# A change to a kernel

A Trainium2 kernel in raw Bass. Each change is traced through the code before it is run; then its result is given, and at the end why.

## The inputs

From the reference program:

~~~python
kernel_name = 'mk_adaln_d1_jaxref_r4_60af2d'
~~~

The reference program's inputs, by name, type and shape:

~~~text
L0_attn_x: float32 [4, 2048, 256]
L0_attn_Wq: float32 [256, 256]
L0_attn_Wk: float32 [256, 256]
L0_attn_Wv: float32 [256, 256]
L0_attn_Wo: float32 [256, 256]
L0_attn_bo: float32 [256]
L0_attn_proj: float32 [16, 64, 16]
L0_ffn_router_prob: float32 [4, 512, 4]
L0_ffn_norm_w: float32 [256]
L0_ffn_norm_b: float32 [256]
L0_ffn_q_w: float32 [256, 256]
L0_ffn_q_b: float32 [256]
L0_ffn_k_w: float32 [256, 256]
L0_ffn_k_b: float32 [256]
L0_ffn_v_w: float32 [256, 256]
L0_ffn_v_b: float32 [256]
L0_ffn_o_w: float32 [256, 256]
L0_ffn_o_b: float32 [256]
L0_c: float32 [4, 256]
L0_wmod: float32 [256, 1536]
~~~

## The kernel

This version passes the check below. Parts that the changes do not touch are left out, as marked.

~~~python
from contextlib import ExitStack
import concourse.bass as bass
from concourse import mybir
F32 = mybir.dt.float32
F32R = mybir.dt.float32r
ALU = mybir.AluOpType
ACT = mybir.ActivationFunctionType
AX = mybir.AxisListType
P = 128
CH = 512
TPC = CH // P
PARTS = ((0, 0), (0, 1), (1, 0))
# ... lines 13 to 30 left out
def adaln_block(nc, x, Wq, Wk, Wv, Wo, bo, proj, norm_w, norm_b, q_w, q_b, k_w, k_b, v_w, v_b, o_w, o_b,
                cond, wmod, out):
    B, T, D = x.shape
    NH, NM, DK = proj.shape
    H2N, EXPERTS = 8, 4
    DH = D // H2N
    KD = D // P
    NT, NC = T // P, T // CH
    GR = NH * NM // P
    assert NC == EXPERTS and NT == NC * TPC and KD == 2 and GR == 8
    PHI = 1.0 / NM ** 0.5
    QS = 1.0 / DK ** 0.5
    SCALE = float(D) ** -0.5
# ... lines 44 to 52 left out
    NU = len(units)
    KT = T // P
    STEPS = KT // 2
    MAXU = TPC * NC
    SLOTS = len(stages) * STEPS
    QS6, KS6, PSUMS = 6, 6, 4
# ... lines 59 to 64 stand in the diff
    stream += [(u, i, kc) for u in range(1, NU) for i in range(TPC) for kc in range(NC)]
    last_of = {u: p for p, (u, _, _) in enumerate(stream)}
# ... lines 67 to 69 left out
    k_scr = nc.dram_tensor("k_scr", (2, D, T), F32, kind="Internal").ap()
    q_scr = nc.dram_tensor("q_scr", (2, D, T), F32, kind="Internal").ap()
    one_scr = nc.dram_tensor("one_scr", (KS6, T), F32, kind="Internal").ap()
    with ExitStack() as ctx:
        def sb(name, shape, dt=F32, stack=ctx):
            return stack.enter_context(nc.sbuf_tensor(name, shape, dt))
        def sem(name):
            return ctx.enter_context(nc.semaphore(name))
        X = sb("X", [P, NT, D])
# ... lines 79 to 81 left out
        WoG, BOG = sb("WoG", [P, KD, D]), sb("BOG", [P, D])
        W2T = sb("W2T", [P, KD, 3 * D])
        OWT = sb("OWT", [P, KD, D])
        OWG = sb("OWG", [P, KD, D])
        PB = sb("PB", [P, 2, 2, CH], F32R)
        MODB = sb("MODB", [P, B, 4, D])
        MODC = sb("MODC", [P, 2, KD, B])
        BO, VB, OB = sb("BO", [P, D]), sb("VB", [P, D]), sb("OB", [P, D])
        COLS = sb("COLS", [P, 4, KD])
        COLM = sb("COLM", [P, 2, 2])
        QBS = sb("QBS", [P, KD])
        ident = sb("ident", [P, P])
# ... lines 94 to 108 left out
        GS = sb("GS", [P, 2, 2, D], stack=s0)
        s0.close()
        s1 = ExitStack()
        QOP = sb("QOP", [97, QS6, CH], F32R, stack=s1)
        KOP = sb("KOP", [97, KS6, T], F32R, stack=s1)
# ... lines 114 to 122 left out
        N2 = sb("N2", [P, 2, 2 * NH], stack=s2)
        QKT = sb("QKT", [P, 2, 4, P], F32R, stack=s2)
        MXK, MXQ = sb("MXK", [P, NH], stack=s2), sb("MXQ", [P, NH], stack=s2)
# ... lines 126 to 137 left out
        PR = sb("PR", [P, 2, 2, 2, CH], stack=s5)
        TS0 = sb("TS0", [P, 2, 2, CH], stack=s5)
# ... lines 140 to 147 stand in the diff
        MXT = sb("MXT", [P, 2, 32])
        s3 = ExitStack()
        NUM = sb("NUM", [P, NC + 1, CH], stack=s3)
        s3.close()
        DENS = sb("DENS", [P, CH])
        KVS = DENS[:].rearrange("p (a j n) -> p a j n", a=2, j=2)
        NUMS = sb("NUMS", [P, 2, CH])
# ... lines 155 to 161 stand in the diff
        def out_ps(e):
            if e == 0:
                return bank(2, 2)
            return bank(0) if e == 1 else bank(1)[:, (0 if e == 2 else 4 * width[2]):][:, 0:TPC * width[e]]
        names = """w_in c_in vec_in pj_in id0 id_ok nb0 mh_ok mk0
                   wT wT_sb pT pT_sb sig sc_ok mod mod_sb setup_ok
# ... lines 168 to 176 stand in the diff
        shift = [S[f"shift{i}"] for i in range(QS6)]
        block = ctx.enter_context(nc.Block())
# ... lines 179 to 184 left out
        def blocks(s):
            n0 = 3 * s + (1 if s > slot_of[0] else 0)
            return [(n0 + t, t) for t in ((0, 1, 2, 3) if expert[s] == 0 else (0, 1, 2))]
        def max_bank(p):
            return p % 3 if p >= INSIDE else 4 + p % 4
        def exps(b, p, n, w, q):
            return 2 * ((NU * b + first_of[p]) * STEPS + n * len(stages[p]) + w) + q + 1
        def score_bank(p, n, w, q):
            return 3 + (exps(0, p, n, w, q) - 1) % 3
        def sums(k):
# ... lines 195 to 202 stand in the diff
        def wait_all(eng, *waits):
            for s_, value in waits:
                eng.wait_ge(s_, value)
        @block.sync
        def _(sp):
            for w, src in enumerate((Wq, Wk, Wv, Wo, q_w, k_w, v_w, o_w)):
                sp.dma_start(WN[:, w], src.rearrange("(e p) d -> p e d", p=P)).then_inc(S["w_in"], 16)
            sp.dma_start(WM[:], wmod.rearrange("(k p) n -> p k n", p=P)).then_inc(S["c_in"], 16)
# ... lines 211 to 213 left out
            for dst, src in ((BO, bo), (VB, v_b), (OB, o_b)):
                sp.dma_start(dst[:], src.rearrange("(a n) -> a n", a=1).broadcast_to([P, D])).then_inc(S["vec_in"], 16)
# ... lines 216 to 218 left out
            sp.wait_ge(S["nb0"], 1)
            for h in range(NH):
                r, c = h % 2 * NM, (h // 8 * 4 + h % 4) * DK
                sp.dma_start(PN[r:r + NM, h // 2, c:c + DK], proj[h]).then_inc(S["pj_in"], 16)
            sp.wait_ge(S["one_set"], 1)
            for i in range(KS6):
                sp.dma_start(one_scr[i:i + 1, :].rearrange("o (p n) -> (o p) n", n=DH), ones[0:T // DH, :]
                             ).then_inc(S["one_st"], 16)
            sp.wait_ge(S["one_st"], 16 * KS6)
# ... lines 228 to 232 left out
            def load_q(b, u):
                h, c = units[u]
                for r, half in ((0, 0), (32, 1), (64, 0)):
                    sp.dma_start(QOP[r:r + DH, u % QS6].bitcast(F32),
                                 q_scr[half, h * DH:(h + 1) * DH, c * CH:(c + 1) * CH]).then_inc(q_in[u % QS6], 16)
            def batch(b, last):
                for s in range(NC):
                    e = expert[s]
# ... lines 241 to 254 stand in the diff
                def load_k(h):
                    for r, half in ((0, 0), (32, 0), (64, 1)):
# ... lines 257 to 271 stand in the diff
                    for u in (2 * p + 1, 2 * p + 2):
                        if u < NU:
                            load_shift(u)
                    if p < len(stages) - 1:
                        wait_all(sp, (S["sc_b"], exps(b, p, STEPS - 1, len(stage) - 1, 1)))
# ... lines 277 to 282 left out
                for k, e in enumerate(results):
                    s = slot_of[e]
                    sp.wait_ge(S["fin"], NC * b + k + 1)
                    sp.dma_start(ov[:, bass.ds(b * NC + e, 1)].rearrange("p o t d -> p (o t) d"),
                                 X[:, slot(s)]).then_inc(st[s], 16)
                    if k > 0 and not last:
                        wait_all(sp, (st[slot_of[results[k - 1]]], 16 * (b + 1)))
# ... lines 290 to 298 left out
        def _(pool):
# ... lines 300 to 314 left out
            def low_h(b, t):
                n = b * NT + t
                wait_all(pool, (S["hT"], KD * (n + 1)), (S["hT_hi"], KD * (n + 1)))
                g.tensor_tensor(HTR[:, 1], HT[:], HTR[:, 0].bitcast(F32), ALU.subtract).then_inc(S["hT_lo"], 1)
            def first_norm(b, t, par, at):
                n = b * NT + t
                if at >= 2:
                    wait_all(pool, (S["xT"], n - 1))
                if at == 0 and b > 0:
                    wait_all(pool, (S["pv"], SLOTS * b))
                wait_all(pool, (S["rstd1"], n + 1))
                g.tensor_scalar(XH[:, par], X[:, t], MV1[:, par, 0:1], RSTD1[:, par:par + 1], ALU.subtract, ALU.mult
                                ).then_inc(S["xh"], 1)
            def norms(b, t, par):
                wait_all(pool, (S["sq"], b * NT + t + 1))
                sq = SQ[:].rearrange("p (h d) -> p h d", d=DK)
                for i, w in enumerate((8, 4, 2)):
                    g.tensor_tensor(sq[:, :, 0:w], sq[:, :, 0:w], sq[:, :, w:2 * w], ALU.add).then_inc(S["n2_half"], 1)
# ... lines 333 to 337 left out
            def prelude(b):
                rsqrt_tile(b, 0, 0)
                first_norm(b, 0, 0, 0)
# ... lines 341 to 346 stand in the diff
                low_h(b, 0)
                norms(b, 0, 0)
                low_h(b, 1)
            def batch(b):
                def rsqrt(cols, ready, signal, n):
                    wait_all(pool, (S[ready], n))
# ... lines 353 to 373 stand in the diff
                        s = it - 1
                        for op, m, ready, signal in ((ALU.mult, 2, "h2a", "h2m"), (ALU.add, 1, "h2m", "h2")):
                            wait_all(pool, (S[ready], (NC if ready == "h2a" else NC - 1) * b + s + 1))
                            g.tensor_tensor(Hh[:, slot(s)], Hh[:, slot(s)],
                                            MODB[:, bass.ds(b, 1), m, :].broadcast_to([P, TPC, D]), op
                                            ).then_inc(S[signal], 1)
                    if it < NC:
# ... lines 381 to 389 stand in the diff
                        own_g(g.tensor_tensor(Hh[:, slot(s), 0:m], Hh[:, slot(s), 0:m], OB[:, 0:m]
                                              .rearrange("p (o d) -> p o d", o=1).broadcast_to([P, TPC, m]), ALU.add))
                    elif step == 1:
# ... lines 393 to 405 stand in the diff
                    pair = PR[:, k % 2, 0:len(stage)]
                    g.tensor_tensor(sums(k)[:, 0:len(stage)], pair[:, :, 0], pair[:, :, 1], ALU.add
# ... lines 408 to 422 left out
        def _(act):
# ... lines 424 to 427 left out
            def modulated(b, t, at):
                n = b * NT + t
                waits = [(S["xT"], n + 1)]
                if at >= 1:
                    waits.append((S["qkv"], n))
                wait_all(act, *waits)
                for k in range(KD):
                    a.activation(HT[:, k], bank(5)[:, D + k * P:D + (k + 1) * P], ACT.Identity,
                                 bias=MODC[:, 0, k, bass.ds(b, 1)], scale=MODC[:, 1, k, bass.ds(b, 1)]
                                 ).then_inc(S["hT"], 1)
                    a.activation(HTR[:, 0, k], bank(5)[:, D + k * P:D + (k + 1) * P], ACT.Identity,
                                 bias=MODC[:, 0, k, bass.ds(b, 1)], scale=MODC[:, 1, k, bass.ds(b, 1)]
                                 ).then_inc(S["hT_hi"], 1)
            def project(b, t, at):
                n = b * NT + t
                act.wait_ge(S["qk"], n + 1)
                if at >= 1:
                    act.wait_ge(S["qkT"], n)
                a.activation(QK[:], bank(4), ACT.Copy).then_inc(S["qk_sb"], 1)
# ... lines 447 to 452 left out
            def transposed(b, t, at):
# ... lines 454 to 457 left out
                a.activation(QKT[:, 0].rearrange("p a n -> p (a n)"), bank(4), ACT.Copy).then_inc(S["qkT_sb"], 1)
            def values_out(b, t, par, at):
# ... lines 460 to 463 left out
                a.activation(V1[:, par], bank(5)[:, 0:D], ACT.Copy).then_inc(S["v_sb"], 1)
            def query_features(b, t, half):
                wait_all(act, (S["eqt"], 2 * (b * NT + t) + half + 1))
                a.activation(PHIQ[:, half * 4:half * 4 + 4, bass.ds(t * P, P)],
                             bank(6).rearrange("p (g n) -> p g n", g=4), ACT.Copy, bias=FAVOR_EPS * PHI,
                             scale=PHI).then_inc(S["phiq"], 1)
            def prelude(b):
# ... lines 471 to 475 left out
                modulated(b, 1, 1)
# ... lines 477 to 500 stand in the diff
                for it in range(NC + 3):
                    if it < NC:
# ... lines 503 to 506 left out
                        a.activation(DENS[:], bank(6), ACT.Copy).then_inc(S["den_sb"], 1)
                        for j in range(2):
# ... lines 509 to 511 left out
                            a.activation(NUMS[:, j], bank(4 + j), ACT.Copy).then_inc(S["num_sb"], 1)
# ... lines 513 to 515 left out
                        for i2 in range(2):
                            half = slice(2 * i2, 2 * i2 + 2)
                            src = R[:, half].rearrange("p i j q (h o) -> p (i j q h) o", o=1)
                            a.activation(RB[:, half].rearrange("p i j (g d) -> p (i j g) d", d=DK),
# ... lines 520 to 537 stand in the diff
                        for k in range(KD if e == 0 else 1):
                            weight, bias = ((COLM[:, e - 2, 0:1], COLM[:, e - 2, 1:2]) if e >= 2 else
                                            (COLS[:, 0, k:k + 1], COLS[:, 1, k:k + 1]))
                            a.activation(XNT[:, k], bank(k), ACT.Identity, bias=bias, scale=weight
                                         ).then_inc(S["xn_sb"], 1)
                def upper_rows(p):
# ... lines 544 to 547 left out
                    a.activation(CS[0:rows, 0], PS[2 * DH:2 * DH + rows, 6, :], ACT.Copy).then_inc(S["cs_up"], 1)
                    act.wait_ge(S["den2"], SLOTS // 2 * b + STEPS // 2 * (p + 1))
# ... lines 550 to 557 stand in the diff
                    for w in range(len(stages[p])):
                        for q in range(2):
                            act.wait_ge(S["sc_b"], exps(b, p, n, w, q))
                            a.activation(PR[:, k % 2, w, q], bank(score_bank(p, n, w, q)), ACT.Exp
# ... lines 562 to 577 left out
        def _(dve):
# ... lines 579 to 583 left out
            own(v.tensor_tensor(SC[:], SC[:], CT[:], ALU.mult))
            for k in range(KD):
# ... lines 586 to 592 stand in the diff
                    src = bank(w).rearrange("p (k n) -> p k n", k=KD)
# ... lines 594 to 606 left out
                v.tensor_scalar(dst[:, :, o * D:(o + 1) * D], bank(w).rearrange("p (k n) -> p k n", k=KD), s, None,
                                ALU.mult).then_inc(S["wT_sb"], 1)
# ... lines 609 to 622 left out
            for b in range(B):
# ... lines 624 to 626 left out
                gate, t0, t1 = MODB[:, b, 0:4:3], GS[:, 0], GS[:, 1]
# ... lines 628 to 653 left out
            def stats_of(b, t, par):
                if t >= 2:
                    dve.wait_ge(S["xh"], b * NT + t - 1)
                return mark(v.bn_stats(STAT1[:, par], X[:, t]))
# ... lines 658 to 666 left out
            def low_qk(b, t):
                n = b * NT + t
                dve.wait_ge(S["qkT_sb"], n + 1)
                v.tensor_tensor(QKT[:, 1].rearrange("p a n -> p (a n)"), bank(4),
                                QKT[:, 0].bitcast(F32).rearrange("p a n -> p (a n)"), ALU.subtract
                                ).then_inc(S["qkT_lo"], 1)
            def heads(ap):
                return ap.rearrange("p (h m) -> p h m", m=NM)
            def largest(src, mx, ready, n):
                dve.wait_ge(ready, n + 1)
                return mark(v.tensor_reduce(mx[:], heads(src), AX.X, ALU.max))
            def with_norm(mx, n2, n, counted):
                dve.wait_ge(S["n2"], n + 1)
                dve.wait_ge(S["dve_own"], counted)
                return mark(v.scalar_tensor_tensor(mx[:], n2, 0.5, mx[:], ALU.mult, ALU.add))
            def shifted(src, mx, dst, counted, signal):
                dve.wait_ge(S["dve_own"], counted)
                v.tensor_tensor(heads(dst), heads(src),
                                mx[:].rearrange("p (h o) -> p h o", o=1).broadcast_to([P, NH, NM]),
                                ALU.subtract).then_inc(signal, 1)
            def batch(b):
                def tile(t, par, at):
                    n = b * NT + t
                    more = at < NT - 3
# ... lines 691 to 710 stand in the diff
                over_tiles(tile)
# ... lines 712 to 723 left out
                def maxima(p0, p1):
                    for p in range(p0, min(p1, NU * MAXU)):
                        u, i, kc = stream[p]
                        dve.wait_ge(S["am"], NU * MAXU * b + p + 1)
                        v.tensor_reduce(MXP[:, u % 2, i, kc:kc + 1], bank(max_bank(p)), AX.X, ALU.max
# ... lines 729 to 738 stand in the diff
                    if it < NC:
# ... lines 740 to 747 left out
                    if 1 <= it <= NC:
                        dve.wait_ge(S["rstd2"], g)
# ... lines 750 to 754 left out
                        v_ins.then_inc(S["h2a"], 1)
                    if it < NC:
                        if it > 0:
                            dve.wait_ge(S["yps"], 2 * g)
                        for i2 in range(2):
                            half = slice(i2 * 2 * P, (i2 + 1) * 2 * P)
                            dve.wait_ge(S["rT"], 2 * g + i2 + 1)
# ... lines 762 to 764 left out
                    if 2 <= it < NC + 2:
                        dve.wait_ge(S["rstd3"], g - 1)
                        if it > 2:
                            dve.wait_ge(S["x2T"], g - 2)
                        for i in range(TPC):
                            t = (it - 2) * TPC + i
                            m = D if expert[it - 2] == 0 else P
                            centred(X2[:, i, 0:m], Hh[:, t, 0:m], t).then_inc(S["x2"], 1)
# ... lines 773 to 780 stand in the diff
                            t = expert[it - 3] * TPC + 2 * i2
                            v.tensor_tensor(V2[:, t:t + 2], bank(i2).rearrange("p (t d) -> p t d", t=2),
                                            VB[:].rearrange("p (o d) -> p o d", o=1).broadcast_to([P, 2, D]), ALU.add
                                            ).then_inc(S["v2_sb"], 1)
                    if it == NC:
                        dve.wait_ge(S["h2a"], g)
# ... lines 787 to 791 left out
                    if it < NC:
                        if it == 0:
                            dve.wait_ge(S["xb"], NT * (b + 1))
                        for i2 in range(2):
                            dve.wait_ge(S["yps"], 2 * g + i2 + 1)
                            half = slice(it * TPC + 2 * i2, it * TPC + 2 * i2 + 2)
                            v.tensor_tensor(X[:, half], bank(6 + i2).rearrange("p (t d) -> p t d", t=2), X[:, half],
                                            ALU.add).then_inc(S["x1"], 1)
# ... lines 800 to 831 left out
            def result(b, k):
                e = results[k]
                s, m = slot_of[e], width[e]
                src = out_ps(e).rearrange("p (t d) -> p t d", t=TPC)
# ... lines 836 to 869 left out
        def _(pe):
            mm, tr = nc.tensor.matmul, nc.tensor.transpose
# ... lines 872 to 904 left out
            def x_transposes(b, t, par, at):
                n = b * NT + t
                pe.wait_ge(S["xh"], n + 1)
# ... lines 908 to 912 left out
            def project(b, t, at):
                n = b * NT + t
                pe.wait_ge(S["hT_lo"], n + 1)
                if at >= 1:
                    pe.wait_ge(S["qkT_lo"], n)
                for m, (x_, w_) in enumerate(PARTS):
                    for k in range(KD):
# ... lines 920 to 925 stand in the diff
                last.then_inc(S["qkv"], 1)
            def qk_transposes(b, t, at):
                n = b * NT + t
                pe.wait_ge(S["qk_sb"], n + 1)
                for q in range(4):
                    last = tr(bank(4)[:, q * P:(q + 1) * P], QK[:, q * P:(q + 1) * P], ident[:])
                last.then_inc(S["qkT"], 1)
            def query_features(b, t, half, at):
                n = b * NT + t
                if half == 0:
                    pe.wait_ge(S["expq"], n + 1)
                    if at >= 1:
                        pe.wait_ge(S["phiq"], 2 * n)
                else:
                    pe.wait_ge(S["phiq"], 2 * n + 1)
                for q in range(4):
                    last = tr(bank(6)[:, q * P:(q + 1) * P], XSQ[:, t % 2, (half * 4 + q) * P:(half * 4 + q + 1) * P], ident[:])
                last.then_inc(S["eqt"], 1)
# ... lines 944 to 954 left out
            def key_values(n, par, at):
                pe.wait_ge(S["phik"], n + 1)
                for a_ in range(2):
                    for j in range(2):
                        for q in range(4):
                            gr = 4 * j + q
                            W = V1[:, par, gr * 2 * DK:(gr + 1) * 2 * DK] if a_ == 0 else ones[:]
                            last = mm(bank(7)[32 * q:32 * q + 32, (2 * a_ + j) * P:(2 * a_ + j + 1) * P], W,
                                      PK[:, par, gr * P:(gr + 1) * P], start=at == 0 and a_ == 0 and j == 0,
                                      stop=at == NT - 1, skip_group_check=True, tile_position=(0, 32 * q))
                last.then_inc(S["kv"], 1)
            def batch(b, following):
                def tile(t, par, at):
# ... lines 968 to 985 stand in the diff
                pe.wait_ge(S["phiq"], 2 * NT * (b + 1))
# ... lines 987 to 991 left out
                pe.wait_ge(S["xq_sb"], NT * (b + 1))
                pe.wait_ge(S["v_sb"], NT * (b + 1))
                def maxima(p0, p1):
                    for p in range(p0, min(p1, NU * MAXU)):
                        u, i, kc = stream[p]
                        h, c = units[u]
                        if p % MAXU == 0:
                            pe.wait_ge(q_in[u % QS6], 48 * (SHN[u % QS6] * b + u // QS6 + 1))
                            if h > 0:
                                pe.wait_ge(S[f"k_in{h}"], 48 * (b + 1))
                        if u == 0 and i == 0:
                            pe.wait_ge(S[f"kf{kc}"], 48 * (b + 1))
                        if p == 0:
                            pe.wait_ge(S["x1"], 2 * NC * (b + 1))
                        back = 3 if p >= INSIDE else 4
                        if p >= back and p - back >= (INSIDE if p >= INSIDE else 0):
                            pe.wait_ge(S["am_rd"], NU * MAXU * b + p - back + 1)
# ... lines 1009 to 1014 stand in the diff
                        cols = slice(it * CH, (it + 1) * CH)
# ... lines 1016 to 1022 left out
                        for j in range(2):
                            if it > 0 and j == 0:
                                pe.wait_ge(S["mt"], 2 * g)
                            for q in range(4):
                                last = mm(bank(4 + j)[32 * q:32 * q + 32, :], NW[:, 4 * j + q],
                                          PHIQ[:, 4 * j + q, cols], start=True, stop=True,
                                          tile_position=(0, 32 * q))
# ... lines 1030 to 1037 left out
                    if it >= 3:
                        s = it - 3
# ... lines 1040 to 1053 stand in the diff
                                if i % 2 == 0 and j == 0:
                                    pe.wait_ge(S["num_sb"], 2 * g + i // 2 + 1)
                                    pe.wait_ge(S["rb"], 2 * g + i // 2 + 1)
                                last = tr(bank(4 + i // 2)[:, (2 * j + i % 2) * P:][:, 0:P], RB[:, i, j], ident[:])
# ... lines 1058 to 1063 stand in the diff
                                          start=k == 0, stop=k == len(ks) - 1)
                            if i % 2 == 1:
                                last.then_inc(S["vp"], 1)
                    if it < NC:
                        pe.wait_ge(S["gated"], 2 * (b + 1))
# ... lines 1069 to 1076 left out
                    if 2 <= it < NC + 2:
                        pe.wait_ge(S["x2"], (g - 1) * TPC)
                        if it >= 3:
                            pe.wait_ge(S["v2_sb"], (g - 2) * 2)
                        for i in range(TPC):
                            for k in range(KD if expert[it - 2] == 0 else 1):
                                last = tr(bank(k)[:, i * P:(i + 1) * P], X2[:, i, k * P:(k + 1) * P], ident[:])
# ... lines 1084 to 1090 stand in the diff
                    m = width[e]
                    pe.wait_ge(S["at"], len(RECIPROCALS) * b + [z for z, _ in RECIPROCALS].index(e) + 1)
                    rows = min(m, P)
                    pe.wait_ge(S["am_rd"], NU * MAXU * (b + 1))
                    if k > 0:
                        pe.wait_ge(S["fin"], NC * b + k)
                    for i in range(TPC):
                        o = out_ps(e)[:, i * m:(i + 1) * m]
                        last = mm(o, NUM[0:rows, e, i * P:(i + 1) * P],
                                  OWG[0:rows, 0, 0:m], start=True, stop=True)
                    last.then_inc(S["ops"], 1)
                def score(k, w, q):
# ... lines 1103 to 1109 stand in the diff
                        pe.wait_ge(S["ex"], exps(b, p, n, w, q) - 3)
                    kt = 2 * n + q
                    mm(bank(score_bank(p, n, w, q)), KOP[:, units[u][0] % KS6, kt * P:(kt + 1) * P],
                       QOP[:, u % QS6], start=True, stop=True).then_inc(S["sc_b"], 1)
# ... lines 1114 to 1117 left out
                    pe.wait_ge(S["ex"], exps(b, p, n, len(stages[p]) - 1, 1))
# ... lines 1119 to 1124 left out
                def denominators(m):
# ... lines 1126 to 1129 left out
                    for q in range(2):
                        for w in range(len(stages[p])):
                            r = 64 * q + 32 * w
# ... lines 1133 to 1139 stand in the diff
                    for i in range(4):
                        maxima(p0 + i, p0 + i + 1)
# ... lines 1142 to 1158 left out
                pe.wait_ge(S["ex"], 2 * NU * STEPS * (b + 1))
                pe.wait_ge(S["at"], len(RECIPROCALS) * (b + 1))
                if following is not None:
                    x_transposes(following, 0, 0, 0)
# ... lines 1163 to 1168 stand in the diff
                if following is not None:
                    qk_transposes(following, 0, 0)
# ... lines 1171 to 1176 stand in the diff
                batch(b, b + 1 if b < B - 1 else None)
_INS = ['L0_attn_x', 'L0_attn_Wq', 'L0_attn_Wk', 'L0_attn_Wv', 'L0_attn_Wo', 'L0_attn_bo', 'L0_attn_proj',
# ... lines 1179 to 1195 left out
~~~

## The check

Each version is built for the chip and then run in the instruction-level simulator with its race detector on. The run must end, and the outputs must be finite and agree with the reference within bounds. A version can fail by a data race, a semaphore race, a deadlock, NaN or inf, wrong values, a read of memory that it has not written, or a refusal by the build. The simulator fills memory that was never written with NaN and refuses most reads of bytes that still belong to an earlier tile.

## Change 1, to the kernel above

~~~diff
--- before.py
+++ after.py
@@ -59,6 +59,7 @@
     NQ = 3 * NC + 1
     QSN = [len(range(i, NQ, 3)) for i in range(3)]
     SHN = [len(range(i, NU, QS6)) for i in range(QS6)]
+    SHD = [len(range(i or QS6, NU, QS6)) for i in range(QS6)]
     LOOK, EARLY = 24, 4
     INSIDE = (NC - 1) * EARLY
     stream = [(0, i, kc) for kc in expert for i in range(TPC)]
@@ -140,8 +141,8 @@
         s5.close()
         X2 = sb("X2", [P, TPC, D])
         XNT = sb("XNT", [P, KD, CH])
-        TMP = sb("TMP", [P, 2, CH])
         QKS = sb("QKS", [P, 3, 2, CH], F32R)
+        XSQ = sb("XSQ", [P, 2, NH * NM])
         TS1 = sb("TS1", [P, 2, 2, CH])
         MXP = sb("MXP", [P, 2, TPC, NC])
         MXN = sb("MXN", [P, 2, 32])
@@ -155,7 +156,6 @@
         R = sb("R", [P, TPC, 2, 4, 2])
         RB = sb("RB", [P, TPC, 2, P])
         MT = sb("MT", [P, 2, CH])
-        XSQ = sb("XSQ", [P, 2, NH * NM])
         PS = ctx.enter_context(nc.psum_tensor("PS", [P, 8, CH], F32))
         def bank(i, n=1):
             return PS[:, i:i + n, :].rearrange("p b n -> p (b n)")
@@ -168,9 +168,9 @@
                    x_first x_rest ve1 rstd1 xh xT hT hT_hi hT_lo qk qkv qk_sb sq v_sb n2 qkT qkT_sb qkT_lo xwk xwq xk_sb xq_sb expk expq
                    phik kv n2_half kv_sb eqt kvT phiq gated xb kw_ok
                    den den_sb num num_sb denT rec rb rT mt yps x1
-                   ve2 rstd2 ve3 rstd3 h2a h2m h2 x2 x2T xn_sb qp q_tmp q_hi q_lo scr0 scr1 scr2 vp v2_sb init_ok
+                   ve2 rstd2 ve3 rstd3 h2a h2m h2 x2 x2T xn_sb qp q_hi q_lo scr0 scr1 scr2 vp v2_sb init_ok
                    q_in0 q_in1 q_in2 q_in3 q_in4 q_in5 kf0 kf1 kf2 kf3 k_in1 k_in2 k_in3 k_in4 k_in5 k_in6 k_in7
-                   one_set one_st k_one am am_rd mxt shift0 shift1 shift2 shift3 shift4 shift5
+                   one_set one_st k_one am am_rd top top_ps top_sb mxt shift0 shift1 shift2 shift3 shift4 shift5
                    sc_b ex pv psum_t den2 cs_up c_out pool_own rcp at at_last base ops fin st0 st1 st2 st3 fin_n dve_own""".split()
         S = {n: sem(n) for n in names}
         q_in = [S[f"q_in{i}"] for i in range(QS6)]
@@ -195,8 +195,13 @@
             return (TS0, TS1)[k % PSUMS // 2][:, k % 2]
         def acc_rows(p):
             return DH * len(stages[p])
+        def qk_bias(t):
+            return QBS[:, t - 2:t - 1] if t >= 2 else COLS[:, 3, t:t + 1]
         def stored(b, n):
             return scr[n % 3], 32 * (QSN[n % 3] * b + n // 3 + 1)
+        def shifted_at(b, u):
+            i = u % QS6
+            return shift[i], 64 * (SHD[i] * b + len(range(i or QS6, u + 1, QS6)))
         def over_tiles(tile):
             for t in range(NT):
                 tile(t, t % 2, t)
@@ -241,14 +246,22 @@
                     for n, t in blocks(s):
                         dst, j = (k_scr, t) if t < 2 else (q_scr, t - 2)
                         sp.wait_ge(S["q_lo"], NQ * b + n + 1)
+                        if s == NC - 1 and t == 0:
+                            for r, half in ((0, 0), (32, 0), (64, 1)):
+                                sp.dma_start(KOP[r:r + DH, 0, e * CH:(e + 1) * CH].bitcast(F32),
+                                             QKS[0:DH, n % 3, half].bitcast(F32)).then_inc(S[f"kf{e}"], 16)
                         for half in range(2):
                             sp.dma_start(dst[half, j * P:(j + 1) * P, e * CH:(e + 1) * CH],
                                          QKS[:, n % 3, half].bitcast(F32)).then_inc(scr[n % 3], 16)
                     n0 = blocks(s)[0][0]
                     wait_all(sp, stored(b, n0), stored(b, n0 + 2))
-                    for r, half in ((0, 0), (32, 0), (64, 1)):
-                        sp.dma_start(KOP[r:r + DH, 0, e * CH:(e + 1) * CH].bitcast(F32),
-                                     k_scr[half, 0:DH, e * CH:(e + 1) * CH]).then_inc(S[f"kf{e}"], 16)
+                    if s < NC - 1:
+                        for r, half in ((0, 0), (32, 0), (64, 1)):
+                            sp.dma_start(KOP[r:r + DH, 0, e * CH:(e + 1) * CH].bitcast(F32),
+                                         k_scr[half, 0:DH, e * CH:(e + 1) * CH]).then_inc(S[f"kf{e}"], 16)
+                    if s == 0:
+                        sp.dma_start(KOP[96:97].bitcast(F32).rearrange("o s t -> o (s t)"),
+                                     one_scr.rearrange("(o s) t -> o (s t)", o=1)).then_inc(S["k_one"], 16)
                     for u in range(QS6):
                         if units[u][1] == e:
                             load_q(b, u)
@@ -257,15 +270,12 @@
                         sp.dma_start(KOP[r:r + DH, h % KS6].bitcast(F32),
                                      k_scr[half, h * DH:(h + 1) * DH, :]).then_inc(S[f"k_in{h}"], 16)
                 def load_shift(u):
-                    sp.wait_ge(S["mxt"], NU * b + u + 1)
+                    sp.wait_ge(S["mxt"], (NU - 1) * b + u)
                     for g in range(4):
                         dst = QOP[96:97, u % QS6, :].bitcast(F32).rearrange("o (t g n) -> o t g n", t=TPC, g=4)[:, :, g]
                         sp.dma_start(dst, MXT[32 * g:32 * g + TPC, u % 2, :]).then_inc(shift[u % QS6], 16)
                 wait_all(sp, *[stored(b, n) for n in range(NQ - 3, NQ)])
-                sp.dma_start(KOP[96:97].bitcast(F32).rearrange("o s t -> o (s t)"),
-                             one_scr.rearrange("(o s) t -> o (s t)", o=1)).then_inc(S["k_one"], 16)
                 load_k(1)
-                load_shift(0)
                 for h in range(2, KS6):
                     load_k(h)
                 for p, stage in enumerate(stages):
@@ -341,6 +351,7 @@
                 rsqrt_tile(b, 1, 1)
                 first_norm(b, 1, 1, 1)
                 rsqrt_tile(b, 2, 0)
+                first_norm(b, 2, 0, 2)
                 gate = MODB[:, bass.ds(b, 1), 0, :]
                 g.tensor_tensor(WoG[:], WoT[:], gate.broadcast_to([P, KD, D]), ALU.mult).then_inc(S["gated"], 1)
                 g.tensor_tensor(BOG[:], BO[:], gate.rearrange("p o d -> p (o d)"), ALU.mult).then_inc(S["gated"], 1)
@@ -353,21 +364,20 @@
                     g.tensor_tensor(RSTD[:, cols], VE[:, cols], minus_half[:, cols], ALU.pow).then_inc(S[signal], 1)
                 def tile(t, par, at):
                     n = b * NT + t
-                    if at < NT - 2:
-                        first_norm(b, t + 2, par, at + 2)
                     if at >= 2:
                         wait_all(pool, (S["kv"], n - 1))
                     wait_all(pool, (S["expk"], n + 1))
                     g.tensor_scalar(PK[:, par], XSK[:], FAVOR_EPS, PHI, ALU.add, ALU.mult).then_inc(S["phik"], 1)
                     if at < NT - 1:
                         norms(b, t + 1, 1 - par)
+                    if at < NT - 2:
+                        low_h(b, t + 2)
+                    src = X[:, t]
+                    wait_all(pool, (S["gated"], 2 * (b + 1)))
+                    g.tensor_tensor(src, src, BOG[:], ALU.add).then_inc(S["xb"], 1)
                     if at < NT - 3:
                         rsqrt_tile(b, t + 3, 1 - par)
-                    wait_all(pool, (S["xh"], n + 1), (S["gated"], 2 * (b + 1)))
-                    src = X[:, bass.ds(t, 1)].rearrange("p t d -> p (t d)")
-                    g.tensor_tensor(src, src, BOG[:], ALU.add).then_inc(S["xb"], 1)
-                    if at < NT - 2:
-                        low_h(b, t + 2)
+                        first_norm(b, t + 3, 1 - par, at + 3)
                 over_tiles(tile)
                 for it in range(NC + 1):
                     if 1 <= it < NC:
@@ -381,9 +391,11 @@
                         rsqrt(slot(it), "ve2", "rstd2", NC * b + it + 1)
                     if it >= 1:
                         rsqrt(slot(it - 1), "ve3", "rstd3", NC * b + it)
+                wait_all(pool, (S["x2"], NT * (b + 1)))
                 own_g = Chain(pool, S["pool_own"])
                 own_g.enter(b, PER_P)
                 gate = MODB[:, bass.ds(b, 1), 3, :]
+                own_g(g.tensor_tensor(OWG[:], OWT[:], gate.broadcast_to([P, KD, D]), ALU.mult))
                 def output_base(e, step):
                     s, m = slot_of[e], width[e]
                     if step == 0:
@@ -393,13 +405,13 @@
                         own_g(g.tensor_tensor(Hh[:, slot(s)], Hh[:, slot(s)], gate.broadcast_to([P, TPC, D]), ALU.mult))
                     else:
                         g.tensor_tensor(X[:, slot(s)], X[:, slot(s)], Hh[:, slot(s)], ALU.add).then_inc(S["base"], 1)
-                wait_all(pool, (S["q_lo"], NQ * (b + 1)))
-                own_g(g.tensor_tensor(OWG[:], OWT[:], gate.broadcast_to([P, KD, D]), ALU.mult))
                 for e in results[:-1]:
                     for step in range(3):
                         output_base(e, step)
                 for k in range(SLOTS):
                     stage = stages[k // STEPS]
+                    if k == 0:
+                        pool.wait_ge(*stored(b, NQ - 2))
                     pool.wait_ge(S["ex"], exps(b, k // STEPS, k % STEPS, len(stage) - 1, 1))
                     if k >= PSUMS:
                         pool.wait_ge(S["den2"], SLOTS // 2 * b + (k - PSUMS) // 2 + 1)
@@ -477,24 +489,22 @@
             def batch(b):
                 def tile(t, par, at):
                     n = b * NT + t
-                    if at >= 1:
-                        query_features(b, t - 1, 0)
+                    if at < NT - 1:
+                        project(b, t + 1, at + 1)
                     act.wait_ge(S["xk_sb"], n + 1)
                     a.activation(XSK[:], XSK[:], ACT.Exp).then_inc(S["expk"], 1)
                     if at < NT - 1:
-                        project(b, t + 1, at + 1)
-                    if at < NT - 1:
                         squares(b, t + 1, at + 1)
-                    if at < NT - 1:
                         values_out(b, t + 1, 1 - par, at + 1)
-                    if at < NT - 1:
                         transposed(b, t + 1, at + 1)
+                    if at < NT - 2:
+                        modulated(b, t + 2, at + 2)
+                    if at >= 1:
+                        query_features(b, t - 1, 0)
+                    act.wait_ge(S["xq_sb"], n + 1)
+                    a.activation(XSQ[:, par], XSQ[:, par], ACT.Exp).then_inc(S["expq"], 1)
                     if at >= 1:
                         query_features(b, t - 1, 1)
-                    if at < NT - 2:
-                        modulated(b, t + 2, at + 2)
-                    act.wait_ge(S["xq_sb"], n + 1)
-                    a.activation(XSQ[:, par], XSQ[:, par], ACT.Exp).then_inc(S["expq"], 1)
                 over_tiles(tile)
                 query_features(b, NT - 1, 0)
                 query_features(b, NT - 1, 1)
@@ -520,18 +530,11 @@
                                          src.broadcast_to([P, 4 * 2 * 4, DK]), ACT.Copy).then_inc(S["rb"], 1)
                     if it >= 3:
                         for n, t in blocks(it - 3):
-                            j = t % 2
                             act.wait_ge(S["qp"], NQ * b + n + 1)
-                            if n >= 2:
-                                act.wait_ge(S["q_lo"], NQ * b + n - 1)
                             if n >= 3:
                                 act.wait_ge(*stored(b, n - 3))
-                            if t >= 2:
-                                kw = dict(bias=QBS[:, j:j + 1], scale=SCALE)
-                            else:
-                                kw = dict(bias=COLS[:, 3, j:j + 1])
-                            a.activation(TMP[:, n % 2], bank(2 + n % 2), ACT.Identity, **kw).then_inc(S["q_tmp"], 1)
-                            a.activation(QKS[:, n % 3, 0], bank(2 + n % 2), ACT.Identity, **kw).then_inc(S["q_hi"], 1)
+                            a.activation(QKS[:, n % 3, 0], bank(2 + n % 2), ACT.Identity, bias=qk_bias(t)
+                                         ).then_inc(S["q_hi"], 1)
                     if 2 <= it < NC + 2:
                         act.wait_ge(S["x2T"], b * NC + it - 1)
                         e = expert[it - 2]
@@ -550,8 +553,12 @@
                     if p >= 1:
                         act.wait_ge(S["c_out"], len(stages) * b + p)
                     a.activation(CS[0:rows, 1], PS[2 * DH:2 * DH + rows, 7, :], ACT.Copy).then_inc(S["cs_up"], 1)
+                act.wait_ge(S["top_ps"], b + 1)
+                a.activation(QOP[96:97, 0, :], PS[96:97, 7, :], ACT.Copy).then_inc(S["top_sb"], 1)
                 for k in range(SLOTS):
                     p, n = k // STEPS, k % STEPS
+                    if k == 1:
+                        wait_all(act, stored(b, NQ - 3), stored(b, NQ - 1))
                     if k >= 2:
                         act.wait_ge(S["pv"], SLOTS * b + k - 1)
                         act.wait_ge(S["psum_t"], SLOTS * b + k - 1)
@@ -586,7 +593,7 @@
                 for b in range(B):
                     v.tensor_copy(SCB[:, k, b], SC[:, k, b:b + 1].broadcast_to([P, P])).then_inc(S["sc_ok"], 1)
             dests = [(W1T, 0, QS), (W1T, 1, QS), (WvT, 0, 1.0), (WoT, 0, 1.0),
-                     (W2T, 0, 1.0), (W2T, 1, 1.0), (W2T, 2, 1.0), (OWT, 0, 1.0)]
+                     (W2T, 0, SCALE), (W2T, 1, 1.0), (W2T, 2, 1.0), (OWT, 0, 1.0)]
             for w, (dst, o, s) in enumerate(dests):
                 dve.wait_ge(S["wT"], w + 1)
                 if w < 2:
@@ -691,20 +698,20 @@
                     k1 = largest(bank(0, 2), MXK, S["xwk"], n)
                     if at == 1:
                         dve.wait_ge(S["x_rest"], 16 * (NC - 1) * (b + 1))
-                    if more:
-                        s1 = stats_of(b, t + 3, 1 - par)
                     k2 = with_norm(MXK, N2[:, par, NH:], n, k1)
                     if at >= 1:
                         dve.wait_ge(S["phik"], n)
                     shifted(bank(0, 2), MXK, XSK[:], k2, S["xk_sb"])
+                    q1 = largest(bank(2, 2), MXQ, S["xwq"], n)
+                    if more:
+                        s1 = stats_of(b, t + 3, 1 - par)
+                    q2 = with_norm(MXQ, N2[:, par, :NH], n, q1)
                     if more:
                         s2 = aggregate(1 - par, s1)
-                    q1 = largest(bank(2, 2), MXQ, S["xwq"], n)
+                    if at < NT - 1:
+                        low_qk(b, t + 1)
                     if more:
                         variance(1 - par, s2)
-                    if at < NT - 1:
-                        low_qk(b, t + 1)
-                    q2 = with_norm(MXQ, N2[:, par, :NH], n, q1)
                     if at >= 1:
                         dve.wait_ge(S["eqt"], 2 * (n - 1))
                     shifted(bank(2, 2), MXQ, XSQ[:, par], q2, S["xq_sb"])
@@ -729,10 +736,15 @@
                                         ).then_inc(S["am_rd"], 1)
                         if p == last_of[u]:
                             dve.wait_ge(S["am_rd"], NU * MAXU * b + p + 1)
+                            if u == 0:
+                                v.tensor_reduce(MXN[:, 0, 0:TPC], MXP[:, 0], AX.X, ALU.max, negate=True
+                                                ).then_inc(S["top"], 1)
+                                continue
+                            if u == 2:
+                                dve.wait_ge(S["top_ps"], b + 1)
                             own(v.tensor_reduce(MXN[:, u % 2, 0:TPC], MXP[:, u % 2], AX.X, ALU.max, negate=True))
-                            if u >= 2:
-                                i2 = (u - 2) % QS6
-                                dve.wait_ge(shift[i2], 64 * (SHN[i2] * b + (u - 2) // QS6 + 1))
+                            if u >= 3:
+                                dve.wait_ge(*shifted_at(b, u - 2))
                             v.transpose(MXT[:, u % 2], MXN[:, u % 2]).then_inc(S["mxt"], 1)
                 for it in range(NC + 3):
                     g = b * NC + it
@@ -773,8 +785,9 @@
                     if it >= 3:
                         for n, t in blocks(it - 3):
                             dve.wait_ge(S["q_hi"], NQ * b + n + 1)
-                            v.tensor_tensor(QKS[:, n % 3, 1], TMP[:, n % 2], QKS[:, n % 3, 0].bitcast(F32),
-                                            ALU.subtract).then_inc(S["q_lo"], 1)
+                            v.scalar_tensor_tensor(QKS[:, n % 3, 1], bank(2 + n % 2), qk_bias(t),
+                                                   QKS[:, n % 3, 0].bitcast(F32), ALU.add, ALU.subtract
+                                                   ).then_inc(S["q_lo"], 1)
                     if it >= 3:
                         for i2 in range(2):
                             dve.wait_ge(S["vp"], 2 * (NC * b + it - 3) + i2 + 1)
@@ -920,6 +933,8 @@
                         last = mm(bank(4), HTR[:, x_, k], W1T[:, w_, k], start=m == 0 and k == 0,
                            stop=m == len(PARTS) - 1 and k == KD - 1)
                 last.then_inc(S["qk"], 1)
+            def project_values(b, t, at):
+                n = b * NT + t
                 pe.wait_ge(S["hT"], KD * (n + 1))
                 for k in range(KD):
                     last = mm(bank(5)[:, 0:D], HT[:, k], WvT[:, k], start=k == 0, stop=k == KD - 1)
@@ -968,18 +983,21 @@
                     n = b * NT + t
                     pe.wait_ge(S["qkT_lo"], n + 1)
                     feature_scores(n, at, 0, 1, "xwk", "xk_sb")
+                    if at >= 2:
+                        query_features(b, t - 2, 1, at - 2)
+                    if at < NT - 1:
+                        project(b, t + 1, at + 1)
                     feature_scores(n, at, 2, 0, "xwq", "xq_sb")
+                    if at < NT - 1:
+                        project_values(b, t + 1, at + 1)
+                        qk_transposes(b, t + 1, at + 1)
                     if at >= 1:
                         query_features(b, t - 1, 0, at - 1)
-                    if at < NT - 1:
-                        project(b, t + 1, at + 1)
-                        qk_transposes(b, t + 1, at + 1)
-                    if at >= 1:
-                        query_features(b, t - 1, 1, at - 1)
                     if at < NT - 2:
                         x_transposes(b, t + 2, par, at + 2)
                     key_values(n, par, at)
                 over_tiles(tile)
+                query_features(b, NT - 2, 1, NT - 2)
                 query_features(b, NT - 1, 0, NT - 1)
                 query_features(b, NT - 1, 1, NT - 1)
                 pe.wait_ge(S["kv_sb"], b + 1)
@@ -1009,6 +1027,15 @@
                         mm(bank(max_bank(p)), QOP[0:96, u % QS6, i * P:(i + 1) * P],
                            KOP[0:96, h % KS6, kc * CH:(kc + 1) * CH], start=True, stop=True
                            ).then_inc(S["am"], 1)
+                def second_qk(some, ks):
+                    for n, t in some:
+                        j, w = t % 2, (1 if t < 2 else 0)
+                        if n >= 2:
+                            pe.wait_ge(S["q_lo"], NQ * b + n - 1)
+                        for k in ks:
+                            last = mm(bank(2 + n % 2), W2T[:, k, w * D + j * P:w * D + (j + 1) * P], XNT[:, k],
+                                      start=k == 0, stop=k == len(ks) - 1)
+                        last.then_inc(S["qp"], 1)
                 for it in range(NC + 3):
                     g = b * NC + it
                     if it < NC:
@@ -1040,14 +1067,9 @@
                         e = expert[s]
                         ks = range(KD if e == 0 else 1)
                         pe.wait_ge(S["xn_sb"], (NC + 1) * b + s + (2 if s >= slot_of[0] else 1))
-                        for n, t in blocks(s):
-                            j, w = t % 2, (1 if t < 2 else 0)
-                            if n >= 2:
-                                pe.wait_ge(S["q_hi"], NQ * b + n - 1)
-                            for k in ks:
-                                last = mm(bank(2 + n % 2), W2T[:, k, w * D + j * P:w * D + (j + 1) * P], XNT[:, k],
-                                          start=k == 0, stop=k == len(ks) - 1)
-                            last.then_inc(S["qp"], 1)
+                        second_qk(blocks(s)[:2], ks)
+                        if it >= NC:
+                            second_qk(blocks(s)[2:], ks)
                     if it < NC:
                         for i in range(TPC):
                             for j in range(2):
@@ -1058,6 +1080,8 @@
                             if i % 2 == 1:
                                 last.then_inc(S["rT"], 1)
                     if it >= 3:
+                        if it < NC:
+                            second_qk(blocks(s)[2:], ks)
                         for i in range(TPC):
                             for k in ks:
                                 last = mm(bank(i // 2)[:, i % 2 * D:(i % 2 + 1) * D], XNT[:, k, i * P:(i + 1) * P], W2T[:, k, 2 * D:],
@@ -1084,7 +1108,7 @@
                         last.then_inc(S["x2T"], 1)
                     if it >= 4:
                         maxima((it - 4) * EARLY, (it - 3) * EARLY)
-                pe.wait_ge(S["q_hi"], NQ * (b + 1))
+                pe.wait_ge(S["q_lo"], NQ * (b + 1))
                 pe.wait_ge(S["v2_sb"], 2 * NC * (b + 1))
                 def output(k):
                     e = results[k]
@@ -1103,7 +1127,7 @@
                     p, n = k // STEPS, k % STEPS
                     u = first_of[p] + w
                     if n == 0 and q == 0:
-                        pe.wait_ge(shift[u % QS6], 64 * (SHN[u % QS6] * b + u // QS6 + 1))
+                        pe.wait_ge(*((S["top_sb"], b + 1) if u == 0 else shifted_at(b, u)))
                     if k == 0 and q == 0:
                         pe.wait_ge(S["am_rd"], NU * MAXU * b + INSIDE)
                     elif k > 1 or exps(0, p, n, w, q) > 3:
@@ -1133,7 +1157,13 @@
                             last = mm(PS[r:r + DH, 7, :], ones[:], sums(2 * m + q)[:, w], start=n == 0,
                                       stop=n == STEPS - 2, tile_position=(0, r))
                     last.then_inc(S["den2"], 1)
-                maxima((NC - 1) * EARLY, LOOK)
+                maxima(INSIDE, MAXU + 3)
+                pe.wait_ge(S["top"], b + 1)
+                for i in range(TPC):
+                    last = mm(PS[96:97, 7, i * P:(i + 1) * P], MXN[:, 0, i:i + 1], ident[:], start=True, stop=True,
+                              tile_position=(0, 96))
+                last.then_inc(S["top_ps"], 1)
+                maxima(MAXU + 3, LOOK)
                 pe.wait_ge(S["k_one"], 16 * (b + 1))
                 for k in range(SLOTS):
                     p0 = LOOK + 4 * k
@@ -1163,6 +1193,7 @@
                 last_output(0)
                 if following is not None:
                     project(following, 0, 0)
+                    project_values(following, 0, 0)
                 for i in range(1, TPC):
                     last = last_output(i)
                 last.then_inc(S["ops"], 1)
@@ -1171,6 +1202,7 @@
                     x_transposes(following, 1, 1, 1)
             x_transposes(0, 0, 0, 0)
             project(0, 0, 0)
+            project_values(0, 0, 0)
             qk_transposes(0, 0, 0)
             x_transposes(0, 1, 1, 1)
             for b in range(B):
~~~

### Trace

**1. The hunks in order.**
- `SHD` is added: shift loads per QOP slot without unit 0.
- `TMP` goes. `XSQ` moves up between `QKS` and `TS1`.
- Semaphores: `q_tmp` leaves; `top`, `top_ps`, `top_sb` arrive.
- `qk_bias` and `shifted_at` are new.
- sync: in the last slot `kf` loads come straight from `QKS`; `k_one` moves to slot 0; `load_shift(0)` goes.
- gpsimd: `first_norm` runs one tile earlier, `xb` and `low_h` move, the `q_lo` wait becomes `x2`, and `k == 0` waits `stored(b, NQ - 2)`.
- scalar: tile reorder, one activation per q/k block, `QOP[96:97, 0]` from bank 7, waits at `k == 1`.
- vector: `W2T` section 0 takes `SCALE`, tile reorder, `top`, and the low part read from PSUM.
- tensor: `project_values` is split off, tile reorder, `second_qk`, and the transposing matmul into bank 7.

**2. Space under `XSQ`.** PR is 2·2·2·512·4 = 16 KiB per partition and TS0 8 KiB, both released by `s5.close()`. The printed lines suggest X2 starts at PR's base, though lines 126 to 137 are left out. Then X2 is [0,4), XNT [4,8), QKS [8,20), XSQ [20,28) and TS1 [28,36) KiB. PR slot 0 covers X2 and XNT, slot 1 covers QKS slots 0 and 1, TS0[:,0] covers QKS slot 2, and TS0[:,1] covers XSQ parity 0. Total growth is negative, since TMP leaves.

**3. Are overlaid bytes free when PR and TS0 are written?** NC = 4, so NQ = 13. Blocks 10, 11, 12 use QKS slots 1, 2, 0. At `k == 1` scalar waits `stored(b, NQ - 3), stored(b, NQ - 1)`: slots 1 and 0, those under PR slot 1. At `k == 0` gpsimd waits `stored(b, NQ - 2)`: slot 2, under TS0[:,0]. PR slot 0 follows `sc_b`, and PE issued it after its X2 and XNT reads. For XSQ in the next batch, vector waits `xwq`, which PE issues after the `sums` matmuls that read TS0. These close.

**4. Direct load from `QKS`.** For `s == NC - 1 and t == 0` three DMAs read slot n%3 and count only in `kf{e}`. If expert 0 is not in the last slot, n = 10 and no later block of the batch uses slot 1. The PR write at `k == 1` comes after `sc_b`, and PE waits every `kf` in unit 0's maxima first. If expert 0 were in the last slot, n would be 9 and block 12 would refill slot 0 after `stored(b, 9)` alone, which does not count the `kf` reads; whether it covers them is left open. The order of `expert` is in left-out lines, so this stays an open condition.

**5. `k_one` moved early.** It writes row 96 of all six KOP slots after slot 0's stores. What shares KOP's bytes is left out. If it is PHIQ, its last reads are the it = 3 matmuls, issued on PE before that pass's `second_qk`; the chain `qp`, `q_hi`, `q_lo`, `stored` follows them. PE still waits `k_one` before the scores.

**6. Unit 0's shift.** Vector reduces with `negate=True` into MXN[:,0,0:4] and raises `top`. PE computes MXN[:,0,i:i+1].T @ ident, a [1,128] row at partition 96, bank 7, columns i·128. This matches the `(t g n)` order of the DMA. Bank 7's maxima (p = 3, 7, 11) were read before `top`. Scalar copies to QOP row 96 and raises `top_sb`; score u = 0 waits for it, and denominators write bank 7 only later. MXN slot 0 is next written for u = 2, which waits `top_ps`. The copy's F32R rounding shifts a whole query row and cancels between numerator and denominator.

**7. Shift counts.** u = 1: `range(1, 2, 6)` gives 64. u = 6: i = 0, `range(6, 7, 6)` gives 64. u = 7: 128. `mxt` rises once per u ≥ 1, so `(NU - 1) * b + u` fits. MXT slot 1 is reused at u = 3 after `shifted_at(b, 1)`; u = 2 is slot 0's first use in the batch.

**8. q/k arithmetic.** Before, scale·PSUM + bias; now SCALE sits in the query weights. w = 0 belongs to t ≥ 2, W2T section 0, and QBS is still the bias. The low part is (bank + bias) − high: one PSUM tensor, one SBUF tensor and a [P,1] scalar, which the Trainium skill's PSUM page permits, with at most one tensor input from PSUM. Vector reads the bank only after `q_hi`, and PE rewrites it after `q_lo` n−1, so the three engines are apart.

**9. Does `second_qk` deadlock at it = 3?** Block 2 waits `q_lo` 1. Vector reaches that after its `rT` wait. PE issues the `rT` transposes before `blocks(s)[2:]`, and blocks 0 and 1 need no wait. Scalar's RB copies precede its q copies. Vector's X2 waits name `x2T` g−2, an earlier PE pass. At it = 4, blocks 3 and 4 wait `q_lo` 2 and 3, already reachable.

**10. Could the reordered tiles deadlock?** Middle tile t. PE's `query_features(t-2, 1)` needs `phiq` of (t−2, 0), which scalar issues in tile t−1 before waiting `xq_sb`. Scalar ends tile t−1 on `eqt` of (t−2, 1). PE reaches that after `qkT_lo` of t, which vector raises in tile t−1 before `xq_sb`; and scalar's `transposed(t)` feeding it also precedes. `project(t+1)` needs `hT_lo` of t+1, from `low_h` in gpsimd tile t−1, fed by `modulated(t+1)` in scalar tile t−1. `x_transposes(t+2)` needs `xh`, now made in gpsimd tile t−1. Vector's `eqt` 2(n−1) comes from the early PE query. First tile: the prelude's third `first_norm` waits `xT` 1, fed by tile 0 alone. Last tile: `query_features(b, NT - 2, 1, NT - 2)` after the loop matches scalar's tile-15 copy. No cycle appears.

**11. Dropped waits in gpsimd.** The `xb` add loses its `xh` wait, but its own `expk` wait descends through tile t's transposes from that `xh`. `rstd1` covers the statistics read. Hh is overwritten by `output_base` after `x2` = NT(b+1), its last vector reader. `own_g` still counts one OWG product.

**12. Weighing.** No certain fault is found. Two conditions rest on left-out lines: expert 0's slot (step 4) and KOP's overlay (step 5). The riskiest new access is PR slot 1 over QKS, closed by `wait_all(act, stored(b, NQ - 3), stored(b, NQ - 1))`. The forecast is a pass, with a data race as the main alternative.

Verdict before the run: it passes the check (chance of passing: 77 in 100).

### Result

The version passed the check. It also gave the right result on a Trainium2 chip.

## Why change 1 passed

A near version failed with a data race:

~~~text
RaceCondition: Single-core race (core 0)
WRITE(TS0) without proper synchronization with prior op READ(QKS) that updates scr2 to 112, but this WRITE only waited on scr2 >= 96. The prior op is SDMA packets on HWDGE queue of SP (qSPDynamicHW) engines 0,1,2,3,4,5,6,7,8,9,10,11,12,13,14,15 (#91 on engine 0).
Prior Instruction I-164 :  SP DMACopy wait:S[q_lo]>=12 out=[dt.float32@k_scr_set+263168:[[2048, 128], [1, 512]]] in=[dt.float32@QKS_set+2048:[[3072, 128], [1, 512]]] queue=qSPDynamicHW mode=Copy oob_is_err=True cce_op=AluOpType.bypass single_packet=False ant_dge_precooked=True  update:S[scr2]+=16
[cut]
~~~

From that version to this one:

~~~diff
--- before.py
+++ after.py
@@ -143,4 +143,5 @@
         XNT = sb("XNT", [P, KD, CH])
         QKS = sb("QKS", [P, 3, 2, CH], F32R)
+        XSQ = sb("XSQ", [P, 2, NH * NM])
         TS1 = sb("TS1", [P, 2, 2, CH])
         MXP = sb("MXP", [P, 2, TPC, NC])
@@ -156,5 +157,4 @@
         RB = sb("RB", [P, TPC, 2, P])
         MT = sb("MT", [P, 2, CH])
-        XSQ = sb("XSQ", [P, 2, NH * NM])
         PS = ctx.enter_context(nc.psum_tensor("PS", [P, 8, CH], F32))
         def bank(i, n=1):
@@ -411,4 +411,6 @@
                 for k in range(SLOTS):
                     stage = stages[k // STEPS]
+                    if k == 0:
+                        pool.wait_ge(*stored(b, NQ - 2))
                     pool.wait_ge(S["ex"], exps(b, k // STEPS, k % STEPS, len(stage) - 1, 1))
                     if k >= PSUMS:
@@ -556,4 +558,6 @@
                 for k in range(SLOTS):
                     p, n = k // STEPS, k % STEPS
+                    if k == 1:
+                        wait_all(act, stored(b, NQ - 3), stored(b, NQ - 1))
                     if k >= 2:
                         act.wait_ge(S["pv"], SLOTS * b + k - 1)
~~~

The riskiest edit takes unit 0's shift off the sync queue. Earlier, `load_shift(0)` followed `wait_all(sp, *[stored(b, n) for n in range(NQ - 3, NQ)])`. The first score waited for that shift, `ex` followed, and the gpsimd sums waited for `ex`. So every store out of `QKS` had landed before `PR` or `TS0` was written. `top_sb` carries no such order.

The replacement is `pool.wait_ge(*stored(b, NQ - 2))` at `k == 0`. Block 11 uses slot 2, and stored(0, 11) is 32·4 = 128 on `scr2`. At `k == 1`, scalar waits for blocks 10 and 12 before it writes `PR` slot 1 over slots 1 and 0.

The near version lacks both waits. Its message names I-164: `q_lo` >= 12 is block 11, and element offset 2048 of a 3072-element row is slot 2, half 0. That read raises `scr2` to 112, while the TS0 write had waited only for 96, the value for block 8.

The rule is in the message: an engine's write must be ordered after the completion of a prior DMA read of its bytes, for instance by its own wait for the full count, or through other engines' waits as on the `ex` path. The `XSQ` move likely puts 8 KiB between `QKS` and `TS1`, so that `TS0[:, 1]` does not fall on `TS1`. That overlap is not run on its own.

The trace in hindsight. The forecast was right. Step 3 decided it: it pairs gpsimd's wait with slot 2 under `TS0[:,0]`, and scalar's waits with slots 1 and 0 under `PR` slot 1; the near version's message confirms the first pair. Step 12 ranked the `PR` access riskiest, while the recorded race is on `TS0`, which step 3 had also closed. Step 2's base address rests on left-out lines; the message agrees that `TS0` reaches `QKS` slot 2. Step 4's place of expert 0, step 5's overlay of KOP with PHIQ, and step 9's block numbers at it = 4 also rest on left-out lines. The message settles the first: the destination offset 263168 of block 11 is 128·2048 + 2·512, so block 11 is t = 1 of expert 2, expert 2 holds the last slot and expert 0 does not. At the KOP overlay the pass shows only that the check found no fault, not what closes that doubt.

To carry over. When a load that queued behind a wait for stores is replaced by an on-chip path, list the buffers overlaid on the stores' source and check that each later writer is ordered after the full count of the last store from its bytes, by its own wait or through other engines' waits.
